# A change to a kernel

A Trainium2 kernel in raw Bass. Each change is traced through the code before it is run; then its result is given, and at the end why.

## The inputs

From the reference program:

~~~python
kernel_name = 'mk_adaln_ffn_d2_seqx_r8_3f1e5d'
~~~

The reference program's inputs, by name, type and shape:

~~~text
x: float32 [64, 32, 512]
itok_B_78_3631: int32 [64]
itok_B_2_6: int32 [64]
L0_cond_log_dt: float32 [32]
L0_cond_C: float32 [32, 64, 2]
L0_cond_log_A_real: float32 [32, 64]
L0_cond_A_imag: float32 [32, 64]
L0_cond_D: float32 [32]
L0_ffn_w1: float32 [1792, 512]
L0_ffn_w1_scale: float32 [14, 4]
L0_ffn_w3: float32 [1792, 512]
L0_ffn_w3_scale: float32 [14, 4]
L0_ffn_w2: float32 [512, 1792]
L0_ffn_w2_scale: float32 [4, 14]
L1_cond_W_gate: float32 [1376, 512]
L1_cond_W_up: float32 [1376, 512]
L1_cond_W_down: float32 [512, 1376]
L1_cond_A_gate: float32 [1, 16, 16, 512]
L1_cond_B_gate: float32 [1, 16, 1376, 16]
L1_cond_A_up: float32 [1, 16, 16, 512]
L1_cond_B_up: float32 [1, 16, 1376, 16]
L1_cond_A_down: float32 [1, 16, 16, 1376]
L1_cond_B_down: float32 [1, 16, 512, 16]
L1_ffn_W: float32 [512, 512]
L1_ffn_b: float32 [512]
~~~

## The kernel

This version passes the check below. Parts that the changes do not touch are left out, as marked.

~~~python
from contextlib import ExitStack
import numpy as np
import concourse.bass as bass
from concourse import mybir
F32 = mybir.dt.float32
F32R = mybir.dt.float32r
BF16 = mybir.dt.bfloat16
I32 = mybir.dt.int32
ALU = mybir.AluOpType
ACT = mybir.ActivationFunctionType
AX = mybir.AxisListType
P = 128
BATCH, HEADS, L = 64, 32, 512
TOK = BATCH * HEADS
KB = L // P
NT = 4
TT = TOK // NT
HPT = HEADS // NT
BPT = BATCH // NT
F0, F1 = 1792, 1376
NF0 = F0 // P
NF1 = -(-F1 // P)
NC0 = NF0 // 2
NC1 = -(-NF1 // 2)
EXP, RANK = 16, 16
GB = P // RANK
NG = BATCH // GB
NSUB = TOK // P
GT = GB * HEADS
NSTATE = 64
NA, NB = 16, 32
KROW = L + P
YD = 3
MAGIC = float(3 << 22)
LN2_HI, LN2_LO = 0.693359375, -2.12194440e-4
LOG2E = 1.4426950408889634
TWO_PI = 6.283185
EPS = 1e-5
def bc(ap, dim, n):
    ap = ap.unsqueeze(dim)
    shape = list(ap.shape)
    shape[dim] = n
    return ap.to_broadcast(shape)
def build(nc, x_t, par, d_row, length, idx, w0, sc0, w1, tab_a, tab_l, tab_bd, wq, bias, rowbase, out):
    with ExitStack() as top:
        scope = [top]
        def sb(name, shape, dt=F32):
            return scope[0].enter_context(nc.sbuf_tensor(name, shape, dt))
        def sem(name):
            return top.enter_context(nc.semaphore(name))
        krev = nc.dram_tensor("krev", (HEADS, KROW), F32, kind="Internal").ap()
        ps_gu = [top.enter_context(nc.psum_tensor(f"ps_gu{i}", [P, 512], F32))[:] for i in range(3)]
        ps_d = top.enter_context(nc.psum_tensor("ps_d", [P, 4, 512], F32))
        ps_t = top.enter_context(nc.psum_tensor("ps_t", [P, 512], F32))
        G_BANK, U_BANK = (0, 2), (1, 0)
# ... lines 56 to 79 left out
        epsb = sb("epsb", [P, 1])
        z = acc[:].rearrange("p k t -> p (k t)").rearrange("p (s n) -> p s n", n=L)
        chain = [0]
        s_chain = sem("s_chain")
        def by_head(t):
            return t[:].rearrange("p k (b h) -> p k b h", h=HEADS)
        def past(eng, s, n):
            if not (isinstance(n, int) and n == 0):
                eng.wait_ge(s, n)
        def mm3(pe, out_ap, st_hi, st_lo, mv_hi, mv_lo, start, stop, skip=False):
            pe.matmul(out_ap, st_hi, mv_hi, start=start, stop=False, skip_group_check=skip)
            pe.matmul(out_ap, st_hi, mv_lo, start=False, stop=False, skip_group_check=skip)
            return pe.matmul(out_ap, st_lo, mv_hi, start=False, stop=stop, skip_group_check=skip)
        s_par, s_drow, s_len, s_ix, s_rb, s_id = (sem(n) for n in ("s_par", "s_drow", "s_len", "s_ix", "s_rb", "s_id"))
        r_row, r_next = sem("r_row"), sem("r_next")
        s_x, s_sc0, s_T = sem("s_x"), sem("s_sc0"), sem("s_T")
        s_grid, s_sin, s_theta, s_sf, s_kp, s_ks, s_kw, s_kz = (sem(n) for n in (
            "s_grid", "s_sin", "s_theta", "s_sf", "s_kp", "s_ks", "s_kw", "s_kz"))
        s_raw0, s_wsc, s_whg, s_wlg, s_whd, s_wld = ([sem(f"{n}{f}") for f in range(2)] for n in (
            "s_raw0_", "s_wsc", "s_whg", "s_wlg", "s_whd", "s_wld"))
        s_conv, s_cmul, s_yhi, s_ylo = sem("s_conv"), sem("s_cmul"), sem("s_yhi"), sem("s_ylo")
# ... lines 101 to 117 left out
        with ExitStack() as layer0:
            scope[0] = layer0
            scale0 = sb("scale0", [P, NF0, 12])
            cmask = sb("cmask", [P, KB, BATCH])
            toep = sb("toep", [P, HPT, L])
            ytmp = sb("ytmp", [P, 2, 2, KB * BATCH])
            w_all = sb("w_all", [P, KB * L])
            par_sb = sb("par_sb", [P, 5, HEADS])
# ... lines 126 to 134 left out
            dm = sb("dm", [1, HEADS, NB])
            onehot = sb("onehot", [1, NA])
            zero = sb("zero", [HEADS, P])
            k_sb = sb("k_sb", [NA, HEADS, NB])
            e2 = sb("e2", [P, 2, HEADS])
            sm = [sb(f"sm{i}", [P, HEADS]) for i in range(16)]
            pin = sb("pin", [P, 9, HEADS])
            pw = sb("pw", [P, 9, HEADS])
            tmp = [sb(f"tmp{i}", [P, 9 * HEADS]) for i in range(4)]
            kint = sb("kint", [P, 9 * HEADS], I32)
            S = sb("S", [P, HEADS, NA])
            S2 = sb("S2", [P, HEADS, NA])
            Fm = sb("Fm", [P, HEADS, NB])
            trig_small = (sb("sin1", [P, HEADS])[:], sb("sin2", [P, HEADS])[:])
            mag = w_all[:, 0:HEADS * (NA + NB)].rearrange("p (h n) -> p h n", h=HEADS)
            theta = toep[:, 0:4].rearrange("p a n -> p (a n)").rearrange("p (h n) -> p h n", n=64)
            trig = toep[:, 4:8].rearrange("p a n -> p (a n)").rearrange("p (h n) -> p h n", n=64)
            rnd = trig
        pk = ps_d[0:NA, 0:2, :].rearrange("a c (h b) -> a (c h) b", b=NB)
        a_hi4, a_lo4, acc4 = by_head(a_hi), by_head(a_lo), by_head(acc)
        conv_bank = (ps_t[:], ps_gu[2])
        acc_tile = [acc4[:, :, :, t * HPT:(t + 1) * HPT] for t in range(NT)]
# ... lines 157 to 186 left out
        CL = NC0 + NC1 - 1
        M1, ML = NC0 * NT, CL * NT
        RL = ML - M1
# ... lines 190 to 200 left out
        def x_tile(a, t, k):
            return a[:, k, :, t * HPT:(t + 1) * HPT]
        def lanes(t):
            return t[:, 0:2].rearrange("p a n -> p (a n)")
        def b_rows(f):
            return lr_raw[:, :, f * 2 * P:(f + 1) * 2 * P]
        def gather(pool, dst, table, group):
            return pool.indirect_dma_start(out=dst, out_offset=None, in_=table,
                                           in_offset=bass.IndirectOffsetOnAxis(ap=group, axis=0))
        with nc.Block() as block:
            @block.sync
            def _(sp):
# ... lines 213 to 221 left out
                with nc.allow_non_contiguous_dma(reason="512 small integers"):
                    for b in range(GB):
                        sp.dma_start(ixr[b * RANK:(b + 1) * RANK, :],
                                     bass.AP(tensor=idx.tensor, offset=b, ap=[[0, RANK], [GB, NG]])).then_inc(s_ix, 16)
                sp.wait_ge(s_grid, 1)
                sp.dma_start(krev[:, L:KROW], zero[:]).then_inc(s_kz, 16)
                sp.wait_ge(s_ks, 1)
                sp.dma_start(krev[:, 0:L].rearrange("h (a b) -> a h b", b=NB), k_sb[:]).then_inc(s_kw, 16)
                sp.wait_ge(s_kw, 16)
                sp.wait_ge(s_kz, 16)
                sp.dma_start(toep[:], bass.AP(tensor=krev.tensor, offset=0,
                                              ap=[[1, P], [KROW, HPT], [1, L]])).then_inc(s_T, 16)
                def weights(c):
                    for f in range(2):
                        sp.wait_ge(s_wlg[f], c)
                        sp.wait_ge(s_wld[f], c)
                        sp.dma_start(raw[:, f].rearrange("p a n -> p (a n)"),
                                     w0[bass.ds(c * 2 + f, 1)].rearrange("a p n -> p (a n)")).then_inc(s_raw0[f], 16)
                weights(1)
                for t in range(1, NT):
                    sp.wait_ge(s_conv, 4 * t)
                    sp.dma_start(toep[:], bass.AP(tensor=krev.tensor, offset=t * HPT * KROW,
                                                  ap=[[1, P], [KROW, HPT], [1, L]])).then_inc(s_T, 16)
                sp.dma_start(w_all[:], wq.rearrange("p k n -> p (k n)")).then_inc(s_wall, 16)
                with sp.Fori(2, NC0) as c:
# ... lines 247 to 274 left out
            def _(pool):
# ... lines 276 to 281 left out
                pool.memset(phase[:, NA:2 * NA], 0.0)
                pool.memset(phase[:, 2 * NA:64], 0.25).then_inc(s_grid, 1)
                pool.iota(lgrid[:, 0:2 * NA], [[0, 2], [-NB, NA]], base=NB * (NA - 1), channel_multiplier=0,
                          allow_small_or_imprecise_dtypes=True)
                pool.iota(lgrid[:, 2 * NA:64], [[-1, NB]], base=NB - 1, channel_multiplier=0,
                          allow_small_or_imprecise_dtypes=True).then_inc(s_grid, 1)
                pool.iota(pos[:], [[P, KB], [0, BATCH]], base=P - 1, channel_multiplier=-1,
                          allow_small_or_imprecise_dtypes=True).then_inc(s_grid, 1)
                pool.memset(lmask[:], 0.5).then_inc(s_grid, 1)
                pool.wait_ge(s_grid, 5)
                lm = lmask[:].rearrange("p (b h) -> p b h", h=HEADS)
                pool.affine_select(out=lm, in_=lm, compare_op=ALU.is_ge, fill=0.0, base=0,
                                   pattern=[[-RANK, GB], [0, HEADS]], channel_multiplier=1).then_inc(s_grid, 1)
                pool.wait_ge(s_grid, 6)
                pool.affine_select(out=lm, in_=lm, compare_op=ALU.is_ge, fill=0.0, base=RANK - 1,
                                   pattern=[[RANK, GB], [0, HEADS]], channel_multiplier=-1).then_inc(s_grid, 1)
                pool.memset(ident_f[:], 0.0).then_inc(s_id, 1)
                pool.wait_ge(s_id, 1)
# ... lines 300 to 318 left out
                def step(t):
                    for g in range(2):
                        gather(pool, lr_raw[:, g], tab_l, rows[:, 2 * t + g:2 * t + g + 1]).then_inc(r_l, 16)
                def lora_down_rows(t):
                    for g in range(2):
                        gather(pool, bd_raw[:, g], tab_bd, rows0[:, 2 * t + g:2 * t + g + 1]).then_inc(r_bd, 16)
# ... lines 325 to 373 left out
            def _(pe):
                pe.wait_ge(s_sf, 4)
                pe.wait_ge(s_grid, 2)
                hb = HEADS // 2
                for c in range(2):
                    pe.matmul(pk[:, c * hb:(c + 1) * hb, :], onehot[:], dm[:, c * hb:(c + 1) * hb, :],
                              start=True, stop=True)
                    for h in range(c * hb, (c + 1) * hb):
                        last = pe.matmul(pk[:, h, :], S[:, h, :], Fm[:, h, :], start=False, stop=True,
                                         skip_group_check=True)
                last.then_inc(s_kp, 1)
                pe.wait_ge(s_x, 16)
                pe.wait_ge(s_id, 2)
                def conv(t):
                    pe.wait_ge(s_T, 16 * (t + 1))
                    for q in range(4):
                        j = 4 * t + q
                        bank = conv_bank[q % 2].rearrange("p (i k b) -> p i k b", i=2, k=KB)
                        if j >= 2:
                            pe.wait_ge(s_cmul, j - 1)
                        if q == 1 and t:
                            pe.wait_ge(s_silu[1], t)
                        for i in range(2):
                            hh = 2 * q + i
                            for d in range(KB):
                                last = pe.matmul(bank[:, i, d:KB, :], toep[:, hh, L - P * (d + 1):L - P * d],
                                                 acc4[:, 0:KB - d, :, t * HPT + hh], start=(d == 0), stop=True,
                                                 skip_group_check=True)
                        last.then_inc(s_conv, 1)
                def chunk(c, first, last_chunk):
                    for t in range(NT):
                        m = c * NT + t
                        if first:
                            conv(t)
                            pe.wait_ge(s_ylo, 4 * (t + 1))
                        for f in range(2):
                            if t == 0:
                                pe.wait_ge(s_wlg[f], c + 1)
                            if not (first and t == 0):
                                pe.wait_ge((s_mul, s_silu)[f][1], m)
                            for k in range(KB):
                                mv = (a_hi4[:, k, :, t * HPT:(t + 1) * HPT], a_lo4[:, k, :, t * HPT:(t + 1) * HPT])
                                last = mm3(pe, ps_gu[G_BANK[f]], gu_hi[:, f, 0, k], gu_lo[:, f, 0, k], *mv,
                                           start=(k == 0), stop=(k == KB - 1))
                            last.then_inc(s_g[f], 1)
                            if f:
                                pe.wait_ge(s_silu[0], m + 1)
                            elif not (first and t == 0):
                                pe.wait_ge(s_mul[0], m)
                            for k in range(KB):
                                mv = (a_hi4[:, k, :, t * HPT:(t + 1) * HPT], a_lo4[:, k, :, t * HPT:(t + 1) * HPT])
                                last = mm3(pe, ps_gu[U_BANK[f]], gu_hi[:, f, 1, k], gu_lo[:, f, 1, k], *mv,
                                           start=(k == 0), stop=(k == KB - 1))
                            last.then_inc(s_u[f], 1)
                        for f in range(2):
                            if t == 0:
                                pe.wait_ge(s_wld[f], c + 1)
                            pe.wait_ge(s_hl[f], m + 1)
                            if f == 0 and not (first and t == 0):
                                pe.wait_ge(s_ev, m)
                            for k in range(KB):
                                last = mm3(pe, ps_d[:, k], dn_hi[:, f, k * P:(k + 1) * P], dn_lo[:, f, k * P:(k + 1) * P],
                                           h_hi[:, f], h_lo[:, f], start=(f == 0), stop=(f == 1), skip=True)
                            last.then_inc(s_d[f], 1)
                chunk(0, True, False)
                with pe.Fori(1, NC0 - 1) as c:
                    chunk(c, False, False)
                chunk(NC0 - 1, False, True)
                def transposes(u, n):
                    pe.wait_ge(c_a[u], n * 16 + 16)
                    past(pe, c_al[u], n)
                    for j in range(2 * KB):
                        last = pe.transpose(a_bank[u][:, j * P:(j + 1) * P], ar_raw[:, u, j * P:(j + 1) * P], ident_f[:])
                    last.then_inc(c_tr[u], 1)
                def pair(i, last_pair):
                    for u in range(2):
# ... lines 450 to 573 left out
                def products(first, end):
                    for s in range(first, end):
                        t = s // 4
                        pe.wait_ge(e_qt, s // 2 + 1)
                        if s >= 2:
                            pe.wait_ge(e_yb, s - 1)
                        for k in range(KB):
                            at = (s % 2) * L + k * P
                            last = pe.matmul(ps_y[s % 2], q_t[:, (s % 4) // 2, t, at:at + P], w_q[:, k],
                                             start=(k == 0), stop=(k == KB - 1))
                        last.then_inc(e_y, 1)
                ahead(0)
                for t in range(NT):
# ... lines 587 to 605 left out
                    for s in range(4):
                        sl = slice(s * P, (s + 1) * P)
                        last = mm3(pe, ps_d[:, s], h_hi[:, 1, sl], h_lo[:, 1, sl], bd_hi[:, s // 2], bd_lo[:, s // 2],
                                   start=False, stop=True, skip=True)
                    last.then_inc(q_bd, 1)
                products(2, 3)
                quantised(2)
# ... lines 613 to 615 left out
                products(4, NSUB)
            @block.scalar
            def _(act):
                act.wait_ge(s_theta, 1)
                act.activation(trig_small[0], sm[3][:], ACT.Sin, scale=TWO_PI).then_inc(s_sin, 1)
                act.activation(trig_small[1], sm[3][:], ACT.Sin, scale=TWO_PI / 2).then_inc(s_sin, 1)
                act.activation(trig, theta, ACT.Sin, scale=TWO_PI).then_inc(s_sin, 1)
                for f in range(2):
                    act.wait_ge(s_wsc[f], 1)
                    act.activation(gu_hi[:, f].rearrange("p a k n -> p (a k n)"),
                                   raw[:, f, 0:2].rearrange("p a n -> p (a n)"), ACT.Copy).then_inc(s_whg[f], 1)
                    act.activation(dn_hi[:, f], raw[:, f, 2], ACT.Copy).then_inc(s_whd[f], 1)
                def chunk(c, first, last_chunk):
                    for t in range(NT):
                        m = c * NT + t
                        if first:
                            for q in range(4):
                                h0 = t * HPT + 2 * q
                                act.wait_ge(s_cmul, 4 * t + q + 1)
                                act.activation(a_hi4[:, :, :, h0:h0 + 2].rearrange("p k b h -> p h k b"),
                                               ytmp[:, q % 2].rearrange("p h (k b) -> p h k b", k=KB), ACT.Copy).then_inc(s_yhi, 1)
                        for f in range(2):
                            act.wait_ge(s_g[f], m + 1)
                            if not (first and t == 0):
                                act.wait_ge(s_hl[f], m)
                            act.activation(s_act[:, f], ps_gu[G_BANK[f]], ACT.Silu).then_inc(s_silu[f], 1)
                            act.wait_ge(s_mul[f], m + 1)
                            if not (first and t == 0):
                                act.wait_ge(s_d[f], m)
                            act.activation(h_hi[:, f], s_act[:, f], ACT.Copy).then_inc(s_hh[f], 1)
                            if t == NT - 1:
                                if last_chunk:
                                    act.wait_ge(s_raw0[f], 16 * (NC0 + 1))
                                else:
                                    act.wait_ge(s_wsc[f], c + 2)
                                act.wait_ge(s_u[f], m + 1)
                                act.activation(gu_hi[:, f].rearrange("p a k n -> p (a k n)"),
                                               raw[:, f, 0:2].rearrange("p a n -> p (a n)"), ACT.Copy).then_inc(s_whg[f], 1)
                        if last_chunk:
                            for k in range(KB):
                                if k < KB - 1:
                                    act.wait_ge(s_evk, (KB - 1) * t + k + 1)
                                else:
                                    act.wait_ge(s_ev, m + 1)
                                act.activation(x_tile(a_hi4, t, k), x_tile(acc4, t, k), ACT.Copy).then_inc(s_x1h, 1)
                        if t == NT - 1:
                            for f in range(2):
                                act.wait_ge(s_d[f], m + 1)
                                act.activation(dn_hi[:, f], raw[:, f, 2], ACT.Copy).then_inc(s_whd[f], 1)
# ... lines 665 to 813 left out
            def _(dve):
                def link(ins):
                    chain[0] += 1
                    ins.then_inc(s_chain, 1)
                    dve.wait_ge(s_chain, chain[0])
                def ts(o, i, a, b, op0, op1=None):
                    link(dve.tensor_scalar(o, i, a, b, op0, op1) if op1 is not None
                         else dve.tensor_scalar(o, i, a, None, op0))
                def tt(o, i, j, op):
                    link(dve.tensor_tensor(o, i, j, op))
                def stt(o, i, s, j, op0, op1):
                    link(dve.scalar_tensor_tensor(out=o, in0=i, scalar=s, in1=j, op0=op0, op1=op1))
                def poly_expm1(p, r):
                    ts(p, r, 1.0 / 5040, None, ALU.mult)
                    for c in (1.0 / 720, 1.0 / 120, 1.0 / 24, 1.0 / 6, 0.5, 1.0):
                        stt(p, p, c, r, ALU.add, ALU.mult)
                def exp32(o, i, n):
                    xc, k, r, p = (t[:, 0:n] for t in tmp)
                    ki = kint[:, 0:n]
                    ts(xc, i, -87.0, 88.0, ALU.max, ALU.min)
                    ts(k, xc, LOG2E, MAGIC, ALU.mult, ALU.add)
                    ts(k, k, MAGIC, None, ALU.subtract)
                    stt(r, k, -LN2_HI, xc, ALU.mult, ALU.add)
                    stt(r, k, -LN2_LO, r, ALU.mult, ALU.add)
                    poly_expm1(p, r)
                    ts(ki, k, 127.0, float(1 << 23), ALU.add, ALU.mult)
                    stt(o, p, 1.0, ki.bitcast(F32), ALU.add, ALU.mult)
                dve.wait_ge(s_par, 16)
                exp32(e2[:].rearrange("p a h -> p (a h)"), par_sb[:, 0:2].rearrange("p a h -> p (a h)"), 2 * HEADS)
                dt, ea = e2[:, 0], e2[:, 1]
                ai_in, c_re, c_im = par_sb[:, 2], par_sb[:, 3], par_sb[:, 4]
                ar, ai, ut, r0, em, y, nr, ni, den, wr, wi, cr, ci, c1, c2, t0 = (t[:] for t in sm)
                stt(ar, ea, -1.0, dt, ALU.mult, ALU.mult)
                tt(ai, ai_in, dt, ALU.mult)
                ts(ut, ai, 0.15915494309189535, None, ALU.mult)
                ts(r0, ut, MAGIC, MAGIC, ALU.add, ALU.subtract)
                tt(r0, ut, r0, ALU.subtract)
                dve.wait_ge(s_grid, 3)
                link(dve.memset(phase[64:P, 2 * NA:64], 0.0))
                tt(theta, bc(r0, 2, 64), bc(lgrid[:], 1, HEADS), ALU.mult)
                tt(theta, theta, bc(phase[:], 1, HEADS), ALU.add)
                ts(rnd, theta, MAGIC, MAGIC, ALU.add, ALU.subtract)
                dve.tensor_tensor(theta, theta, rnd, ALU.subtract).then_inc(s_theta, 1)
                tt(pin[:], bc(ar, 1, 9), bc(pow2[:], 2, HEADS), ALU.mult)
                exp32(pw[:].rearrange("p a h -> p (a h)"), pin[:].rearrange("p a h -> p (a h)"), 9 * HEADS)
                link(dve.memset(mag[:, :, NA - 1:NA], 1.0))
                link(dve.memset(mag[:, :, NA + NB - 1:NA + NB], 1.0))
                for k in range(5):
                    n, e = 1 << k, NA + NB
                    tt(mag[:, :, e - 2 * n:e - n], mag[:, :, e - n:e], bc(pw[:, k], 2, n), ALU.mult)
                for k in range(4):
                    n, e = 1 << k, NA
                    tt(mag[:, :, e - 2 * n:e - n], mag[:, :, e - n:e], bc(pw[:, 5 + k], 2, n), ALU.mult)
                ts(y, ar, -60.0, 1.0 / 64, ALU.max, ALU.mult)
                poly_expm1(em, y)
                for _ in range(6):
                    stt(em, em, 2.0, em, ALU.add, ALU.mult)
                dve.wait_ge(s_sin, 2)
                sn, sh = trig_small[0], trig_small[1]
                tt(t0, sh, sh, ALU.mult)
                ts(t0, t0, 2.0, None, ALU.mult)
                tt(nr, em, t0, ALU.mult)
                tt(nr, em, nr, ALU.subtract)
                tt(nr, nr, t0, ALU.subtract)
                stt(ni, em, 1.0, sn, ALU.add, ALU.mult)
                tt(den, ea, ea, ALU.mult)
                tt(t0, ai_in, ai_in, ALU.mult)
                tt(den, den, t0, ALU.add)
                link(dve.reciprocal(den, den))
                tt(wr, ni, ai_in, ALU.mult)
                tt(t0, nr, ea, ALU.mult)
                tt(wr, wr, t0, ALU.subtract)
                tt(wr, wr, den, ALU.mult)
                tt(wi, ni, ea, ALU.mult)
                tt(t0, nr, ai_in, ALU.mult)
                tt(wi, wi, t0, ALU.add)
                stt(wi, wi, -1.0, den, ALU.mult, ALU.mult)
                tt(cr, c_re, wr, ALU.mult)
                tt(t0, c_im, wi, ALU.mult)
                tt(cr, cr, t0, ALU.subtract)
                tt(ci, c_re, wi, ALU.mult)
                tt(t0, c_im, wr, ALU.mult)
                tt(ci, ci, t0, ALU.add)
                ts(c1[0:64], cr[0:64], 2.0, None, ALU.mult)
                ts(c1[64:P], ci[64:P], -2.0, None, ALU.mult)
                ts(c2[0:64], ci[0:64], -2.0, None, ALU.mult)
                ts(c2[64:P], cr[64:P], -2.0, None, ALU.mult)
                dve.wait_ge(s_sin, 3)
                tt(S[:], bc(c1, 2, NA), trig[:, :, 0:NA], ALU.mult)
                tt(S2[:], bc(c2, 2, NA), trig[:, :, NA:2 * NA], ALU.mult)
                tt(S[:], S[:], S2[:], ALU.add)
                dve.tensor_tensor(S[:], S[:], mag[:, :, 0:NA], ALU.mult).then_inc(s_sf, 1)
                dve.tensor_tensor(Fm[:], trig[:, :, 2 * NA:64], mag[:, :, NA:NA + NB], ALU.mult).then_inc(s_sf, 1)
                dve.wait_ge(s_drow, 16)
                dve.tensor_copy(dm[:, :, NB - 1], drow[:]).then_inc(s_sf, 1)
                dve.memset(onehot[:, NA - 1:NA], 1.0).then_inc(s_sf, 1)
                dve.wait_ge(s_kp, 1)
                dve.tensor_copy(k_sb[:], pk).then_inc(s_ks, 1)
                dve.wait_ge(s_len, 16)
                link(dve.tensor_copy(len_f[:], len_i[:]))
                dve.wait_ge(s_grid, 4)
                link(dve.tensor_tensor(cmask[:], pos[:], bc(len_f[:], 1, KB), ALU.is_lt))
                dve.wait_ge(s_sc0, 16)
                for f in range(2):
                    dve.wait_ge(s_raw0[f], 16)
                    w = raw[:, f].rearrange("p a (k n) -> p (a k) n", n=P)
                    dve.tensor_tensor(w, w, bc(scale0[:, f], 2, P), ALU.mult).then_inc(s_wsc[f], 1)
                for f in range(2):
                    dve.wait_ge(s_whg[f], 1)
# ... lines 923 to 925 left out
                    dve.wait_ge(s_whd[f], 1)
                    dve.tensor_tensor(dn_lo[:, f], raw[:, f, 2], dn_hi[:, f].bitcast(F32), ALU.subtract).then_inc(s_wld[f], 1)
                def low_half(t, q):
                    j = 4 * t + q
                    h0 = t * HPT + 2 * q
                    dve.wait_ge(s_yhi, j + 1)
                    hv = a_hi4[:, :, :, h0:h0 + 2].rearrange("p k b h -> p h k b").bitcast(F32)
                    dve.tensor_tensor(a_lo4[:, :, :, h0:h0 + 2].rearrange("p k b h -> p h k b"),
                                      ytmp[:, q % 2].rearrange("p h (k b) -> p h k b", k=KB), hv, ALU.subtract).then_inc(s_ylo, 1)
                def chunk(c, first, last_chunk):
                    for t in range(NT):
                        m = c * NT + t
                        if first:
                            for q in range(4):
                                dve.wait_ge(s_conv, 4 * t + q + 1)
                                if 4 * t + q >= 2:
                                    dve.wait_ge(s_yhi, 4 * t + q - 1)
                                    dve.wait_ge(s_ylo, 4 * t + q - 1)
                                dve.tensor_tensor(ytmp[:, q % 2], conv_bank[q % 2].rearrange("p (i n) -> p i n", i=2),
                                                  bc(cmask[:].rearrange("p k b -> p (k b)"), 1, 2), ALU.mult).then_inc(s_cmul, 1)
                                if q:
                                    low_half(t, q - 1)
                            low_half(t, 3)
                        for f in range(2):
                            dve.wait_ge(s_u[f], m + 1)
                            dve.wait_ge(s_silu[f], m + 1)
                            dve.tensor_tensor(s_act[:, f], s_act[:, f], ps_gu[U_BANK[f]], ALU.mult).then_inc(s_mul[f], 1)
                            dve.wait_ge(s_hh[f], m + 1)
                            if not (first and t == 0):
                                dve.wait_ge(s_d[f], m)
                            dve.tensor_tensor(h_lo[:, f], s_act[:, f], h_hi[:, f].bitcast(F32), ALU.subtract).then_inc(s_hl[f], 1)
                            if t == NT - 1:
                                dve.wait_ge(s_whg[f], c + 2)
                                dve.tensor_tensor(gu_lo[:, f].rearrange("p a k n -> p (a k n)"),
                                                  raw[:, f, 0:2].rearrange("p a n -> p (a n)"),
                                                  gu_hi[:, f].rearrange("p a k n -> p (a k n)").bitcast(F32),
                                                  ALU.subtract).then_inc(s_wlg[f], 1)
                        if t == 1 and not last_chunk:
                            for f in range(2):
                                dve.wait_ge(s_raw0[f], c * 16 + 32)
                                w = raw[:, f].rearrange("p a (k n) -> p (a k) n", n=P)
                                sc = scale0[:, bass.ds(c * 2 + (2 + f), 1)].rearrange("p a c -> p (a c)")
                                dve.tensor_tensor(w, w, bc(sc, 2, P), ALU.mult).then_inc(s_wsc[f], 1)
                        dve.wait_ge(s_d[1], m + 1)
                        if last_chunk:
                            for k in range(KB + 1):
                                if k < KB:
                                    v = x_tile(acc4, t, k)
                                    dve.tensor_tensor(v, v, ps_d[:, k].rearrange("p (b h) -> p b h", h=HPT),
                                                      ALU.add).then_inc(s_evk if k < KB - 1 else s_ev, 1)
                                if k:
                                    dve.wait_ge(s_x1h, KB * t + k)
                                    dve.tensor_tensor(x_tile(a_lo4, t, k - 1), x_tile(acc4, t, k - 1),
                                                      x_tile(a_hi4, t, k - 1).bitcast(F32), ALU.subtract).then_inc(s_x1l, 1)
                        else:
                            dve.tensor_tensor(acc_tile[t], acc_tile[t],
                                              ps_d[:].rearrange("p k (b h) -> p k b h", h=HPT), ALU.add).then_inc(s_ev, 1)
                        if t == NT - 1:
                            for f in range(2):
                                dve.wait_ge(s_whd[f], c + 2)
                                dve.tensor_tensor(dn_lo[:, f], raw[:, f, 2], dn_hi[:, f].bitcast(F32),
                                                  ALU.subtract).then_inc(s_wld[f], 1)
                dve.wait_ge(s_id, 2)
                dve.tensor_copy(ident_b[:], ident_f[:]).then_inc(s_id, 1)
                chunk(0, True, False)
                dve.wait_ge(s_wall, 16)
                dve.tensor_reduce(wsum[:], w_all[:], AX.X, ALU.add, apply_absolute_value=True).then_inc(s_wsum, 1)
                with dve.Fori(1, NC0 - 1) as c:
                    chunk(c, False, False)
                chunk(NC0 - 1, False, True)
                def split(u, n):
                    dve.wait_ge(c_ah[u], n + 1)
                    dve.tensor_tensor(ar_lo[:, u].rearrange("p k n -> p (k n)"), a_bank[u],
                                      ar_hi[:, u].rearrange("p k n -> p (k n)").bitcast(F32), ALU.subtract).then_inc(c_al[u], 1)
                def pair(i, last_pair):
                    for u in range(2):
# ... lines 1002 to 1016 left out
                def link(ins):
                    chain[0] += 1
                    ins.then_inc(s_chain, 1)
                    dve.wait_ge(s_chain, chain[0])
# ... lines 1021 to 1172 left out
def kernel(**inputs):
# ... lines 1174 to 1176 left out
    def stack2(v):
        return np.concatenate([v, v], axis=0)
# ... lines 1179 to 1189 left out
    def slots(gate, up, down, rows_reversed):
        return np.stack([by_block(gate, rows_reversed), by_block(up, rows_reversed),
                         down.reshape(L, -1, P).transpose(1, 2, 0)], axis=2).reshape(-1, P, 3 * L)
# ... lines 1193 to 1217 left out
    for name, v in lay.items():
        v = np.ascontiguousarray(v)
        arrays["in_" + name] = v
        args.append(nc.dram_tensor("in_" + name, v.shape, mybir.dt.from_np(v.dtype), kind="ExternalInput").ap())
    args.append(nc.dram_tensor("out_0", (BATCH, HEADS, L), F32, kind="ExternalOutput").ap())
# ... lines 1223 to 1226 left out
~~~

## The check

Each version is built for the chip and then run in the instruction-level simulator with its race detector on. The run must end, and the outputs must be finite and agree with the reference within bounds. A version can fail by a data race, a semaphore race, a deadlock, NaN or inf, wrong values, a read of memory that it has not written, or a refusal by the build. The simulator fills memory that was never written with NaN and refuses most reads of bytes that still belong to an earlier tile.

## Change 1, to the kernel above

~~~diff
--- before.py
+++ after.py
@@ -80,6 +80,7 @@
         epsb = sb("epsb", [P, 1])
         z = acc[:].rearrange("p k t -> p (k t)").rearrange("p (s n) -> p s n", n=L)
         chain = [0]
+        pool_chain = [0]
         s_chain = sem("s_chain")
         def by_head(t):
             return t[:].rearrange("p k (b h) -> p k b h", h=HEADS)
@@ -93,8 +94,11 @@
         s_par, s_drow, s_len, s_ix, s_rb, s_id = (sem(n) for n in ("s_par", "s_drow", "s_len", "s_ix", "s_rb", "s_id"))
         r_row, r_next = sem("r_row"), sem("r_next")
         s_x, s_sc0, s_T = sem("s_x"), sem("s_sc0"), sem("s_T")
-        s_grid, s_sin, s_theta, s_sf, s_kp, s_ks, s_kw, s_kz = (sem(n) for n in (
-            "s_grid", "s_sin", "s_theta", "s_sf", "s_kp", "s_ks", "s_kw", "s_kz"))
+        s_grid, s_sin, s_theta, s_sf, s_kp, s_ks, s_kz = (sem(n) for n in (
+            "s_grid", "s_sin", "s_theta", "s_sf", "s_kp", "s_ks", "s_kz"))
+        s_kw = [sem(f"s_kw{i}") for i in range(2)]
+        s_step, s_pw, s_mag, s_coef, s_plink, s_T0, s_den = (
+            sem(n) for n in ("s_step", "s_pw", "s_mag", "s_coef", "s_plink", "s_T0", "s_den"))
         s_raw0, s_wsc, s_whg, s_wlg, s_whd, s_wld = ([sem(f"{n}{f}") for f in range(2)] for n in (
             "s_raw0_", "s_wsc", "s_whg", "s_wlg", "s_whd", "s_wld"))
         s_conv, s_cmul, s_yhi, s_ylo = sem("s_conv"), sem("s_cmul"), sem("s_yhi"), sem("s_ylo")
@@ -137,7 +141,7 @@
             zero = sb("zero", [HEADS, P])
             k_sb = sb("k_sb", [NA, HEADS, NB])
             e2 = sb("e2", [P, 2, HEADS])
-            sm = [sb(f"sm{i}", [P, HEADS]) for i in range(16)]
+            sm = [sb(f"sm{i}", [P, HEADS]) for i in range(18)]
             pin = sb("pin", [P, 9, HEADS])
             pw = sb("pw", [P, 9, HEADS])
             tmp = [sb(f"tmp{i}", [P, 9 * HEADS]) for i in range(4)]
@@ -150,7 +154,7 @@
             theta = toep[:, 0:4].rearrange("p a n -> p (a n)").rearrange("p (h n) -> p h n", n=64)
             trig = toep[:, 4:8].rearrange("p a n -> p (a n)").rearrange("p (h n) -> p h n", n=64)
             rnd = trig
-        pk = ps_d[0:NA, 0:2, :].rearrange("a c (h b) -> a (c h) b", b=NB)
+        pk = ps_d[0:NA, :, 0:HPT * NB].rearrange("a t (h b) -> a t h b", b=NB)
         a_hi4, a_lo4, acc4 = by_head(a_hi), by_head(a_lo), by_head(acc)
         conv_bank = (ps_t[:], ps_gu[2])
         acc_tile = [acc4[:, :, :, t * HPT:(t + 1) * HPT] for t in range(NT)]
@@ -225,12 +229,16 @@
                                      bass.AP(tensor=idx.tensor, offset=b, ap=[[0, RANK], [GB, NG]])).then_inc(s_ix, 16)
                 sp.wait_ge(s_grid, 1)
                 sp.dma_start(krev[:, L:KROW], zero[:]).then_inc(s_kz, 16)
-                sp.wait_ge(s_ks, 1)
-                sp.dma_start(krev[:, 0:L].rearrange("h (a b) -> a h b", b=NB), k_sb[:]).then_inc(s_kw, 16)
-                sp.wait_ge(s_kw, 16)
-                sp.wait_ge(s_kz, 16)
-                sp.dma_start(toep[:], bass.AP(tensor=krev.tensor, offset=0,
-                                              ap=[[1, P], [KROW, HPT], [1, L]])).then_inc(s_T, 16)
+                for i, hs in enumerate((slice(0, HPT), slice(HPT, HEADS))):
+                    sp.wait_ge(s_ks, (1, NT)[i])
+                    sp.dma_start(krev[hs, 0:L].rearrange("h (a b) -> a h b", b=NB), k_sb[:, hs]).then_inc(s_kw[i], 16)
+                    if i == 0:
+                        sp.wait_ge(s_kw[0], 16)
+                        sp.wait_ge(s_kz, 16)
+                        for n in range(2):
+                            sp.dma_start(toep[:, n * (HPT // 2):(n + 1) * (HPT // 2)],
+                                         bass.AP(tensor=krev.tensor, offset=n * (HPT // 2) * KROW,
+                                                 ap=[[1, P], [KROW, HPT // 2], [1, L]])).then_inc((s_T0, s_T)[n], 16)
                 def weights(c):
                     for f in range(2):
                         sp.wait_ge(s_wlg[f], c)
@@ -238,6 +246,7 @@
                         sp.dma_start(raw[:, f].rearrange("p a n -> p (a n)"),
                                      w0[bass.ds(c * 2 + f, 1)].rearrange("a p n -> p (a n)")).then_inc(s_raw0[f], 16)
                 weights(1)
+                sp.wait_ge(s_kw[1], 16)
                 for t in range(1, NT):
                     sp.wait_ge(s_conv, 4 * t)
                     sp.dma_start(toep[:], bass.AP(tensor=krev.tensor, offset=t * HPT * KROW,
@@ -287,6 +296,65 @@
                           allow_small_or_imprecise_dtypes=True).then_inc(s_grid, 1)
                 pool.iota(pos[:], [[P, KB], [0, BATCH]], base=P - 1, channel_multiplier=-1,
                           allow_small_or_imprecise_dtypes=True).then_inc(s_grid, 1)
+                def link(ins):
+                    pool_chain[0] += 1
+                    ins.then_inc(s_plink, 1)
+                    pool.wait_ge(s_plink, pool_chain[0])
+                def ts(o, i, a, b, op0, op1=None):
+                    link(pool.tensor_scalar(o, i, a, b, op0, op1) if op1 is not None
+                         else pool.tensor_scalar(o, i, a, 0.0, op0, ALU.add))
+                def tt(o, i, j, op):
+                    link(pool.tensor_tensor(o, i, j, op))
+                def stt(o, i, s, j, op0, op1):
+                    ts(t2, i, s, None, op0)
+                    tt(o, t2, j, op1)
+                def poly_expm1(p, r):
+                    ts(p, r, 1.0 / 5040, None, ALU.mult)
+                    for c in (1.0 / 720, 1.0 / 120, 1.0 / 24, 1.0 / 6, 0.5, 1.0):
+                        stt(p, p, c, r, ALU.add, ALU.mult)
+                dt, ea = e2[:, 0], e2[:, 1]
+                ai_in, c_re, c_im = par_sb[:, 2], par_sb[:, 3], par_sb[:, 4]
+                ar, ai, ut, r0, em, y, nr, ni, den, wr, wi, cr, ci, c1, c2, t0, t1, t2 = (t[:] for t in sm)
+                pool.wait_ge(s_par, 16)
+                pool.wait_ge(s_step, 1)
+                ts(y, ar, -60.0, 1.0 / 64, ALU.max, ALU.mult)
+                poly_expm1(em, y)
+                for _ in range(6):
+                    stt(em, em, 2.0, em, ALU.add, ALU.mult)
+                pool.wait_ge(s_sin, 2)
+                sn, sh = trig_small[0], trig_small[1]
+                tt(t0, sh, sh, ALU.mult)
+                ts(t0, t0, 2.0, None, ALU.mult)
+                tt(nr, em, t0, ALU.mult)
+                tt(nr, em, nr, ALU.subtract)
+                tt(nr, nr, t0, ALU.subtract)
+                stt(ni, em, 1.0, sn, ALU.add, ALU.mult)
+                pool.wait_ge(s_den, 1)
+                tt(wr, ni, ai_in, ALU.mult)
+                tt(t0, nr, ea, ALU.mult)
+                tt(wr, wr, t0, ALU.subtract)
+                tt(wr, wr, den, ALU.mult)
+                tt(wi, ni, ea, ALU.mult)
+                tt(t0, nr, ai_in, ALU.mult)
+                tt(wi, wi, t0, ALU.add)
+                stt(wi, wi, -1.0, den, ALU.mult, ALU.mult)
+                tt(cr, c_re, wr, ALU.mult)
+                tt(t0, c_im, wi, ALU.mult)
+                tt(cr, cr, t0, ALU.subtract)
+                tt(ci, c_re, wi, ALU.mult)
+                tt(t0, c_im, wr, ALU.mult)
+                tt(ci, ci, t0, ALU.add)
+                ts(c1[0:64], cr[0:64], 2.0, None, ALU.mult)
+                ts(c1[64:P], ci[64:P], -2.0, None, ALU.mult)
+                ts(c2[0:64], ci[0:64], -2.0, None, ALU.mult)
+                pool.tensor_scalar(c2[64:P], cr[64:P], -2.0, 0.0, ALU.mult, ALU.add).then_inc(s_coef, 1)
+                pool.wait_ge(s_coef, 1)
+                link(pool.memset(mag[:, :, NA - 1:NA], 1.0))
+                pool.wait_ge(s_pw, 1)
+                for k in range(4):
+                    n, e = 1 << k, NA
+                    tt(mag[:, :, e - 2 * n:e - n], mag[:, :, e - n:e], bc(pw[:, 5 + k], 2, n), ALU.mult)
+                pool.sem_inc(s_mag, 1)
                 pool.memset(lmask[:], 0.5).then_inc(s_grid, 1)
                 pool.wait_ge(s_grid, 5)
                 lm = lmask[:].rearrange("p (b h) -> p b h", h=HEADS)
@@ -374,19 +442,20 @@
             def _(pe):
                 pe.wait_ge(s_sf, 4)
                 pe.wait_ge(s_grid, 2)
-                hb = HEADS // 2
-                for c in range(2):
-                    pe.matmul(pk[:, c * hb:(c + 1) * hb, :], onehot[:], dm[:, c * hb:(c + 1) * hb, :],
-                              start=True, stop=True)
-                    for h in range(c * hb, (c + 1) * hb):
-                        last = pe.matmul(pk[:, h, :], S[:, h, :], Fm[:, h, :], start=False, stop=True,
+                for t in range(NT):
+                    pe.matmul(pk[:, t], onehot[:], dm[:, t * HPT:(t + 1) * HPT, :], start=True, stop=True)
+                    for h in range(HPT):
+                        last = pe.matmul(pk[:, t, h, :], S[:, t * HPT + h, :], Fm[:, t * HPT + h, :], start=False, stop=True,
                                          skip_group_check=True)
-                last.then_inc(s_kp, 1)
+                    last.then_inc(s_kp, 1)
                 pe.wait_ge(s_x, 16)
                 pe.wait_ge(s_id, 2)
                 def conv(t):
-                    pe.wait_ge(s_T, 16 * (t + 1))
+                    if t:
+                        pe.wait_ge(s_T, 16 * (t + 1))
                     for q in range(4):
+                        if t == 0 and q % 2 == 0:
+                            pe.wait_ge((s_T0, s_T)[q // 2], 16)
                         j = 4 * t + q
                         bank = conv_bank[q % 2].rearrange("p (i k b) -> p i k b", i=2, k=KB)
                         if j >= 2:
@@ -404,7 +473,6 @@
                     for t in range(NT):
                         m = c * NT + t
                         if first:
-                            conv(t)
                             pe.wait_ge(s_ylo, 4 * (t + 1))
                         for f in range(2):
                             if t == 0:
@@ -425,6 +493,8 @@
                                 last = mm3(pe, ps_gu[U_BANK[f]], gu_hi[:, f, 1, k], gu_lo[:, f, 1, k], *mv,
                                            start=(k == 0), stop=(k == KB - 1))
                             last.then_inc(s_u[f], 1)
+                        if first and t + 1 < NT:
+                            conv(t + 1)
                         for f in range(2):
                             if t == 0:
                                 pe.wait_ge(s_wld[f], c + 1)
@@ -435,6 +505,7 @@
                                 last = mm3(pe, ps_d[:, k], dn_hi[:, f, k * P:(k + 1) * P], dn_lo[:, f, k * P:(k + 1) * P],
                                            h_hi[:, f], h_lo[:, f], start=(f == 0), stop=(f == 1), skip=True)
                             last.then_inc(s_d[f], 1)
+                conv(0)
                 chunk(0, True, False)
                 with pe.Fori(1, NC0 - 1) as c:
                     chunk(c, False, False)
@@ -616,24 +687,29 @@
                 products(4, NSUB)
             @block.scalar
             def _(act):
-                act.wait_ge(s_theta, 1)
+                act.wait_ge(s_step, 1)
                 act.activation(trig_small[0], sm[3][:], ACT.Sin, scale=TWO_PI).then_inc(s_sin, 1)
                 act.activation(trig_small[1], sm[3][:], ACT.Sin, scale=TWO_PI / 2).then_inc(s_sin, 1)
+                act.wait_ge(s_theta, 1)
                 act.activation(trig, theta, ACT.Sin, scale=TWO_PI).then_inc(s_sin, 1)
+                for t in range(NT):
+                    act.wait_ge(s_kp, t + 1)
+                    act.activation(k_sb[:, t * HPT:(t + 1) * HPT], pk[:, t], ACT.Copy).then_inc(s_ks, 1)
                 for f in range(2):
                     act.wait_ge(s_wsc[f], 1)
                     act.activation(gu_hi[:, f].rearrange("p a k n -> p (a k n)"),
                                    raw[:, f, 0:2].rearrange("p a n -> p (a n)"), ACT.Copy).then_inc(s_whg[f], 1)
                     act.activation(dn_hi[:, f], raw[:, f, 2], ACT.Copy).then_inc(s_whd[f], 1)
+                def conv_high(t):
+                    for q in range(4):
+                        h0 = t * HPT + 2 * q
+                        act.wait_ge(s_cmul, 4 * t + q + 1)
+                        act.activation(a_hi4[:, :, :, h0:h0 + 2].rearrange("p k b h -> p h k b"),
+                                       ytmp[:, q % 2].rearrange("p h (k b) -> p h k b", k=KB), ACT.Copy).then_inc(s_yhi, 1)
+                conv_high(0)
                 def chunk(c, first, last_chunk):
                     for t in range(NT):
                         m = c * NT + t
-                        if first:
-                            for q in range(4):
-                                h0 = t * HPT + 2 * q
-                                act.wait_ge(s_cmul, 4 * t + q + 1)
-                                act.activation(a_hi4[:, :, :, h0:h0 + 2].rearrange("p k b h -> p h k b"),
-                                               ytmp[:, q % 2].rearrange("p h (k b) -> p h k b", k=KB), ACT.Copy).then_inc(s_yhi, 1)
                         for f in range(2):
                             act.wait_ge(s_g[f], m + 1)
                             if not (first and t == 0):
@@ -651,6 +727,8 @@
                                 act.wait_ge(s_u[f], m + 1)
                                 act.activation(gu_hi[:, f].rearrange("p a k n -> p (a k n)"),
                                                raw[:, f, 0:2].rearrange("p a n -> p (a n)"), ACT.Copy).then_inc(s_whg[f], 1)
+                        if first and t + 1 < NT:
+                            conv_high(t + 1)
                         if last_chunk:
                             for k in range(KB):
                                 if k < KB - 1:
@@ -842,73 +920,41 @@
                 exp32(e2[:].rearrange("p a h -> p (a h)"), par_sb[:, 0:2].rearrange("p a h -> p (a h)"), 2 * HEADS)
                 dt, ea = e2[:, 0], e2[:, 1]
                 ai_in, c_re, c_im = par_sb[:, 2], par_sb[:, 3], par_sb[:, 4]
-                ar, ai, ut, r0, em, y, nr, ni, den, wr, wi, cr, ci, c1, c2, t0 = (t[:] for t in sm)
+                ar, ai, ut, r0, em, y, nr, ni, den, wr, wi, cr, ci, c1, c2, t0, t1, t2 = (t[:] for t in sm)
                 stt(ar, ea, -1.0, dt, ALU.mult, ALU.mult)
                 tt(ai, ai_in, dt, ALU.mult)
                 ts(ut, ai, 0.15915494309189535, None, ALU.mult)
                 ts(r0, ut, MAGIC, MAGIC, ALU.add, ALU.subtract)
                 tt(r0, ut, r0, ALU.subtract)
+                dve.sem_inc(s_step, 1)
                 dve.wait_ge(s_grid, 3)
                 link(dve.memset(phase[64:P, 2 * NA:64], 0.0))
                 tt(theta, bc(r0, 2, 64), bc(lgrid[:], 1, HEADS), ALU.mult)
                 tt(theta, theta, bc(phase[:], 1, HEADS), ALU.add)
                 ts(rnd, theta, MAGIC, MAGIC, ALU.add, ALU.subtract)
                 dve.tensor_tensor(theta, theta, rnd, ALU.subtract).then_inc(s_theta, 1)
+                tt(den, ea, ea, ALU.mult)
+                tt(t1, ai_in, ai_in, ALU.mult)
+                tt(den, den, t1, ALU.add)
+                dve.reciprocal(den, den).then_inc(s_den, 1)
                 tt(pin[:], bc(ar, 1, 9), bc(pow2[:], 2, HEADS), ALU.mult)
                 exp32(pw[:].rearrange("p a h -> p (a h)"), pin[:].rearrange("p a h -> p (a h)"), 9 * HEADS)
-                link(dve.memset(mag[:, :, NA - 1:NA], 1.0))
+                dve.sem_inc(s_pw, 1)
                 link(dve.memset(mag[:, :, NA + NB - 1:NA + NB], 1.0))
                 for k in range(5):
                     n, e = 1 << k, NA + NB
                     tt(mag[:, :, e - 2 * n:e - n], mag[:, :, e - n:e], bc(pw[:, k], 2, n), ALU.mult)
-                for k in range(4):
-                    n, e = 1 << k, NA
-                    tt(mag[:, :, e - 2 * n:e - n], mag[:, :, e - n:e], bc(pw[:, 5 + k], 2, n), ALU.mult)
-                ts(y, ar, -60.0, 1.0 / 64, ALU.max, ALU.mult)
-                poly_expm1(em, y)
-                for _ in range(6):
-                    stt(em, em, 2.0, em, ALU.add, ALU.mult)
-                dve.wait_ge(s_sin, 2)
-                sn, sh = trig_small[0], trig_small[1]
-                tt(t0, sh, sh, ALU.mult)
-                ts(t0, t0, 2.0, None, ALU.mult)
-                tt(nr, em, t0, ALU.mult)
-                tt(nr, em, nr, ALU.subtract)
-                tt(nr, nr, t0, ALU.subtract)
-                stt(ni, em, 1.0, sn, ALU.add, ALU.mult)
-                tt(den, ea, ea, ALU.mult)
-                tt(t0, ai_in, ai_in, ALU.mult)
-                tt(den, den, t0, ALU.add)
-                link(dve.reciprocal(den, den))
-                tt(wr, ni, ai_in, ALU.mult)
-                tt(t0, nr, ea, ALU.mult)
-                tt(wr, wr, t0, ALU.subtract)
-                tt(wr, wr, den, ALU.mult)
-                tt(wi, ni, ea, ALU.mult)
-                tt(t0, nr, ai_in, ALU.mult)
-                tt(wi, wi, t0, ALU.add)
-                stt(wi, wi, -1.0, den, ALU.mult, ALU.mult)
-                tt(cr, c_re, wr, ALU.mult)
-                tt(t0, c_im, wi, ALU.mult)
-                tt(cr, cr, t0, ALU.subtract)
-                tt(ci, c_re, wi, ALU.mult)
-                tt(t0, c_im, wr, ALU.mult)
-                tt(ci, ci, t0, ALU.add)
-                ts(c1[0:64], cr[0:64], 2.0, None, ALU.mult)
-                ts(c1[64:P], ci[64:P], -2.0, None, ALU.mult)
-                ts(c2[0:64], ci[0:64], -2.0, None, ALU.mult)
-                ts(c2[64:P], cr[64:P], -2.0, None, ALU.mult)
                 dve.wait_ge(s_sin, 3)
+                dve.wait_ge(s_coef, 1)
                 tt(S[:], bc(c1, 2, NA), trig[:, :, 0:NA], ALU.mult)
                 tt(S2[:], bc(c2, 2, NA), trig[:, :, NA:2 * NA], ALU.mult)
                 tt(S[:], S[:], S2[:], ALU.add)
+                dve.tensor_tensor(Fm[:], trig[:, :, 2 * NA:64], mag[:, :, NA:NA + NB], ALU.mult).then_inc(s_sf, 1)
+                dve.wait_ge(s_mag, 1)
                 dve.tensor_tensor(S[:], S[:], mag[:, :, 0:NA], ALU.mult).then_inc(s_sf, 1)
-                dve.tensor_tensor(Fm[:], trig[:, :, 2 * NA:64], mag[:, :, NA:NA + NB], ALU.mult).then_inc(s_sf, 1)
                 dve.wait_ge(s_drow, 16)
                 dve.tensor_copy(dm[:, :, NB - 1], drow[:]).then_inc(s_sf, 1)
                 dve.memset(onehot[:, NA - 1:NA], 1.0).then_inc(s_sf, 1)
-                dve.wait_ge(s_kp, 1)
-                dve.tensor_copy(k_sb[:], pk).then_inc(s_ks, 1)
                 dve.wait_ge(s_len, 16)
                 link(dve.tensor_copy(len_f[:], len_i[:]))
                 dve.wait_ge(s_grid, 4)
@@ -932,20 +978,20 @@
                     hv = a_hi4[:, :, :, h0:h0 + 2].rearrange("p k b h -> p h k b").bitcast(F32)
                     dve.tensor_tensor(a_lo4[:, :, :, h0:h0 + 2].rearrange("p k b h -> p h k b"),
                                       ytmp[:, q % 2].rearrange("p h (k b) -> p h k b", k=KB), hv, ALU.subtract).then_inc(s_ylo, 1)
+                def masked(t):
+                    for q in range(4):
+                        dve.wait_ge(s_conv, 4 * t + q + 1)
+                        if 4 * t + q >= 2:
+                            dve.wait_ge(s_yhi, 4 * t + q - 1)
+                            dve.wait_ge(s_ylo, 4 * t + q - 1)
+                        dve.tensor_tensor(ytmp[:, q % 2], conv_bank[q % 2].rearrange("p (i n) -> p i n", i=2),
+                                          bc(cmask[:].rearrange("p k b -> p (k b)"), 1, 2), ALU.mult).then_inc(s_cmul, 1)
+                        if q:
+                            low_half(t, q - 1)
+                    low_half(t, 3)
                 def chunk(c, first, last_chunk):
                     for t in range(NT):
                         m = c * NT + t
-                        if first:
-                            for q in range(4):
-                                dve.wait_ge(s_conv, 4 * t + q + 1)
-                                if 4 * t + q >= 2:
-                                    dve.wait_ge(s_yhi, 4 * t + q - 1)
-                                    dve.wait_ge(s_ylo, 4 * t + q - 1)
-                                dve.tensor_tensor(ytmp[:, q % 2], conv_bank[q % 2].rearrange("p (i n) -> p i n", i=2),
-                                                  bc(cmask[:].rearrange("p k b -> p (k b)"), 1, 2), ALU.mult).then_inc(s_cmul, 1)
-                                if q:
-                                    low_half(t, q - 1)
-                            low_half(t, 3)
                         for f in range(2):
                             dve.wait_ge(s_u[f], m + 1)
                             dve.wait_ge(s_silu[f], m + 1)
@@ -960,6 +1006,8 @@
                                                   raw[:, f, 0:2].rearrange("p a n -> p (a n)"),
                                                   gu_hi[:, f].rearrange("p a k n -> p (a k n)").bitcast(F32),
                                                   ALU.subtract).then_inc(s_wlg[f], 1)
+                        if first and t + 1 < NT:
+                            masked(t + 1)
                         if t == 1 and not last_chunk:
                             for f in range(2):
                                 dve.wait_ge(s_raw0[f], c * 16 + 32)
@@ -987,6 +1035,7 @@
                                                   ALU.subtract).then_inc(s_wld[f], 1)
                 dve.wait_ge(s_id, 2)
                 dve.tensor_copy(ident_b[:], ident_f[:]).then_inc(s_id, 1)
+                masked(0)
                 chunk(0, True, False)
                 dve.wait_ge(s_wall, 16)
                 dve.tensor_reduce(wsum[:], w_all[:], AX.X, ALU.add, apply_absolute_value=True).then_inc(s_wsum, 1)
~~~

### Trace

1. Hunks in order.
- A Python counter `pool_chain` is added.
- `s_kw` becomes a pair, and `s_step, s_pw, s_mag, s_coef, s_plink, s_T0, s_den` are added.
- `sm` grows from 16 to 18 tiles of `[P, HEADS]`, 256 bytes per partition.
- `pk` now takes columns 0:256 of all four banks of `ps_d`.
- sync: the `krev` store is split into heads 0:8 and 8:32. The first `toep` load is split into slots 0:4 (`s_T0`) and 4:8 (`s_T`). The `s_kw[1]` wait comes after `weights(1)`.
- pool: it takes the coefficient arithmetic and the first 16 columns of `mag`.
- PE: `pk` is built per tile with four `s_kp` increments. `conv(0)` is hoisted, and `conv(t+1)` sits between gate/up and down.
- scalar: an `s_step` wait is added and `s_theta` moves. The `k_sb` copies are added, and `conv_high` is moved.
- vector: the moved arithmetic is removed, `den` comes earlier, the `k_sb` copy is removed, and `masked` is moved.

2. `pk` shapes. `HPT*NB` = 8*32 = 256 fp32, half a bank. `pk[:, t]` is [16, 8, 32] and the moving operand `dm[:, 8t:8t+8, :]` is [1, 8, 32], so they agree. In bank t the `onehot` matmul with `start=True` clears the bank's bits and sets those of its 256 columns. The eight `start=False` matmuls then add 32 columns each. No second `start=True` falls in that bank, so no partial sum is lost.

3. Could scalar read a bank that PE is writing? `act.wait_ge(s_kp, t + 1)` guards the copy of bank t. That increment rides on the bank's last matmul, and PE is then in bank t+1. The next write to `ps_d` is the down product, which waits for `s_hl[0]` >= 1. That follows `s_hh[0]`, issued by scalar after all four copies. Scalar may read PSUM, and `k_sb` is fp32 in SBUF.

4. `k_sb` to `krev`. The sync queue waits for `s_ks` 1, stores heads 0:8, then at i = 1 waits for 4 and stores heads 8:32, which are copies 1 to 3. The `toep` loads read rows 0-3 and 4-7. The furthest element is 7*640 + 127 + 511 = 5118, and row 8 starts at 5120, so the concurrent second store is disjoint. `s_kw[0]` and `s_kz` are waited for before the loads, and `s_kw[1]` before the t = 1 load. Each store has its own semaphore, so neither count can be filled by the other.

5. `toep` aliases `theta` (slots 0:4) and `trig` (4:8). Does the earlier load overwrite live data? The load follows `s_ks` >= 1, hence `s_kp` >= 1, hence `s_sf` >= 4. The four `s_sf` increments ride on `Fm`, `S`, `dm` and `onehot`. `S`, `S2` and `Fm` are the last consumers of `trig`, and `theta` was consumed by the activation behind `s_sin` = 3. Both are dead by then.

6. `s_T` counts. The n = 1 load brings 16, and the loads for t = 1, 2, 3 bring 32, 48, 64. `conv(0)` waits for `s_T0` at q = 0 and for `s_T` >= 16 at q = 2, where heads 4 to 7 are read. The t = 1 load is issued only after `s_conv` >= 4, after that wait has passed, so two `s_T` loads are never in flight together. `conv(1)` waits for 32 and `conv(3)` for 64, as before.

7. Pool inputs. `ar` is written by a linked instruction and then `dve.sem_inc(s_step, 1)` is issued. The Trainium skill warns that a sequencer increment does not signal completion. Here `link` has already waited for `s_chain` from each preceding producer, r0's last write included, so the increment follows the data. `s_pw` follows the linked end of `exp32`, and `pool.sem_inc(s_mag, 1)` follows a linked `tt`. `s_den` and `s_coef` ride on the producing instructions.

8. Pool arithmetic. `stt` makes t2 = in op0 scalar, then out = t2 op1 in1. For `stt(em, em, 2.0, em, ...)` this is (em+2)*em, the removed formula. `stt(wi, wi, -1.0, den)` gives -wi*den. The one-op `ts` adds 0.0, which changes no finite value materially. All operands are fp32 in SBUF, with no PSUM access. Each result waits on `s_plink`, except the last, `c2[64:P]`, which waits on `s_coef`, so the lag between Q7 cores cannot expose stale bytes. `c1` and `c2` are filled in both halves, and `s_coef` is behind the earlier links.

9. Scratch sharing. Vector uses `t1` for the denominator; pool uses `t0` and `t2`. `den` is written by vector and read by pool only after `s_den`. `y`, `em`, `nr`, `ni`, `wr`, `wi`, `cr` and `ci` are no longer touched by vector in the printed lines. `sm[3]`, r0, is read by scalar after `s_step` and is not rewritten.

10. `mag`. Pool writes columns 0:16 of each head: seed at 15, then 14:15, 12:14, 8:12, 0:8. Vector writes 16:48. The byte sets are interleaved yet disjoint. Vector reads 0:16 after `s_mag` and its own part after links. The `w_all` load comes after `s_conv` >= 12, long after `s_sf`.

11. Startup cycle? Pool waits for `s_par`, `s_step`, `s_sin` 2, `s_den`, `s_pw`. Vector produces the latter ones before its first wait on `s_coef`, and scalar needs only `s_step` for two sines. The `s_grid` numbering is unchanged: the insertion sits between `pos` (4, consistent with the later wait for 5 after `lmask`) and `lmask`. `s_id` arrives later but nothing pool waits for here depends on it.

12. Moved convolution, banks. `conv(t+1)` uses `ps_t` and `ps_gu[2]`, and `G_BANK[1]` is also 2. For `conv(1)`, j = 5 at q = 1 waits for `s_cmul` >= 4 and `s_silu[1]` >= 1, so tile 0's gate in bank 2 has been read. Nothing between q = 1 and the next gate writes it. Tile 1's gate follows `s_ylo` >= 8, which implies `s_cmul` = 8, so both conv banks are drained. At `conv(3)`, `s_silu[1]` >= 3 covers m = 2. The down product uses `ps_d` only.

13. Moved convolution, progress. Tile 0: PE issues gate/up, then conv q = 0 and q = 1. Scalar and vector complete both f passes, which need `s_g`, `s_u`, `s_silu`, `s_mul`, `s_hh` and no `s_d`. Scalar enters `conv_high(1)` and vector `masked(1)`, so `s_cmul` goes to 5 and PE's j = 6 passes. PE then does down, and vector waits for `s_d[1]` >= 1. Tile 1: the f passes wait for `s_d[f]` >= 1, already issued. Down at m = 1 waits for `s_ev` >= 1, given before vector's tile 1 passes. Tile 3 has no conv on any of the three engines, since all three use `first and t + 1 < NT`. The f-level `s_wsc` wait at t = 3 is met by vector's scaling at t = 1, after `masked(2)`.

14. Data behind the moved work. `conv(t+1)` reads `acc4` heads 8(t+1) onward, while vector's residual add touches only heads of t or t-1. `conv_high(t+1)` writes `a_hi4` heads of tile t+1 while PE reads those of t. `ytmp` reuse at j = 4 waits for `s_yhi` and `s_ylo` 3, the last user being j = 2.

15. Removed waits. Vector's `s_kp` wait guarded only the `pk` copy, and the following `len_f`, `cmask` and `raw` work touches nothing PE reads. Its `s_sin` 2 wait is subsumed by 3. Sync still waits for `s_wlg` and `s_wld` at 1 in `weights(1)`, produced by vector before `masked(0)`. Parts of pool's later code and the first input loads are left out; no verdict rests on them.

16. Weighing. No fault was found in the printed lines. The riskiest new access is conv's write of `ps_gu[2]` right after the gate of the same tile, closed by `pe.wait_ge(s_silu[1], t)` called with t+1. Residual risk lies in left-out lines and a small SBUF growth. The forecast is that the version passes.

Verdict before the run: it passes the check (chance of passing: 86 in 100).

### Result

The version passed the check.

## Why change 1 passed

A near version failed with a data race:

~~~text
PsumBankConflict: PSUM bank conflict (core 0): Activation READ(ps_d) and the earlier PE WRITE(ps_d) both use PSUM bank 3, partitions 0-31, and nothing orders them: the earlier instruction is PE instruction #17 and engine Activation is only synchronized with PE instructions through #9.
Prior Instruction I-605 :  PE Matmult out=[dt.float32@ps_d_set+480:[[2048, 16], [1, 32]]] in=[dt.float32@Fm_set+480:[[1024, 128], [1, 32]], dt.float32@S_set+240:[[512, 128], [1, 16]]] start_tensor_calc=False stop_tensor_calc=True tile_size=(128, 32) tile_position=(0, 0) 
[cut]
~~~

From that version to this one (the hunks that bear on the fault; 3 others are left out):

~~~diff
--- before.py
+++ after.py
@@ -155,5 +155,5 @@
             trig = toep[:, 4:8].rearrange("p a n -> p (a n)").rearrange("p (h n) -> p h n", n=64)
             rnd = trig
-        pk = ps_d[0:NA, 0:2, :].rearrange("a c (h b) -> a (c h) b", b=NB)
+        pk = ps_d[0:NA, :, 0:HPT * NB].rearrange("a t (h b) -> a t h b", b=NB)
         a_hi4, a_lo4, acc4 = by_head(a_hi), by_head(a_lo), by_head(acc)
         conv_bank = (ps_t[:], ps_gu[2])
@@ -443,13 +443,10 @@
                 pe.wait_ge(s_sf, 4)
                 pe.wait_ge(s_grid, 2)
-                hb = HEADS // 2
-                for c in range(2):
-                    pe.matmul(pk[:, c * hb:(c + 1) * hb, :], onehot[:], dm[:, c * hb:(c + 1) * hb, :],
-                              start=True, stop=True)
-                    for h in range(c * hb, (c + 1) * hb):
-                        last = pe.matmul(pk[:, h, :], S[:, h, :], Fm[:, h, :], start=False, stop=True,
+                for t in range(NT):
+                    pe.matmul(pk[:, t], onehot[:], dm[:, t * HPT:(t + 1) * HPT, :], start=True, stop=True)
+                    for h in range(HPT):
+                        last = pe.matmul(pk[:, t, h, :], S[:, t * HPT + h, :], Fm[:, t * HPT + h, :], start=False, stop=True,
                                          skip_group_check=True)
-                        if h in (HPT - 1, HEADS - 1):
-                            last.then_inc(s_kp, 1)
+                    last.then_inc(s_kp, 1)
                 pe.wait_ge(s_x, 16)
                 pe.wait_ge(s_id, 2)
@@ -696,7 +693,7 @@
                 act.wait_ge(s_theta, 1)
                 act.activation(trig, theta, ACT.Sin, scale=TWO_PI).then_inc(s_sin, 1)
-                for i, hs in enumerate((slice(0, HPT), slice(HPT, HEADS))):
-                    act.wait_ge(s_kp, i + 1)
-                    act.activation(k_sb[:, hs], pk[:, hs], ACT.Copy).then_inc(s_ks, 1)
+                for t in range(NT):
+                    act.wait_ge(s_kp, t + 1)
+                    act.activation(k_sb[:, t * HPT:(t + 1) * HPT], pk[:, t], ACT.Copy).then_inc(s_ks, 1)
                 for f in range(2):
                     act.wait_ge(s_wsc[f], 1)
~~~

The easiest place to break is the overlap of PE still building later heads of the kernel row with scalar's copy of the first eight out of `ps_d`. The passing version gives each group of eight heads its own bank: `pk = ps_d[0:NA, :, 0:HPT * NB]`. `last.then_inc(s_kp, 1)` rides on that bank's final matmul, and scalar waits `act.wait_ge(s_kp, t + 1)` before reading `pk[:, t]`.

The near version packed `pk` into `ps_d[0:NA, 0:2, :]`, so heads 0 to 15 shared one bank. Its first `s_kp` came at h = 7, PE instruction 9 (one onehot matmul plus eight), the message's "only synchronized with PE instructions through #9". PE instruction 17 is head 15, matching `S_set+240` and `Fm_set+480`, which writes columns 480 to 511 of that bank. The reader is likely the copy of heads 0:8; the message gives it no id. The columns are disjoint, but the conflict goes by bank and partitions.

The deciding rule is in the message and in the Trainium skill's PSUM page: two engines may not use one bank and 32-partition quadrant at once, whatever the address; on trn2 that pairing raises `PSUM_COLLISION`. The near version was not run on a chip. The next reuse of `ps_d`, the down product, waits on `s_hl[0]`, behind all four copies.

The trace in hindsight. The forecast was right. Steps 2 and 3 decided it: one group per bank, and `s_kp` on the bank's last matmul. That is the protection the near version lacked, though step 16 ranked the write of `ps_gu[2]` as riskier.

Step 12 is false where it says "Nothing between q = 1 and the next gate writes it": q = 3 also writes `ps_gu[2]`, since `conv_bank[3 % 2]` is that bank. In `conv(1)` this is j = 7, and `pe.wait_ge(s_cmul, j - 1)`, a wait for 6, orders it after vector's read of j = 5. The conclusion stands.

The pass settles, for the simulator, the order of the moved convolution and of the pool arithmetic. Step 11's `s_grid` count of 4 at `pos` leaned on one increment in left-out lines, inferred from the wait for 5.

To carry over. When a PSUM evacuation is split so that one engine copies early results while TensorE still writes later ones, check that each semaphore increment closes a whole bank and quadrant, because disjoint columns of one bank still conflict.
